# A change to a kernel

A Trainium2 kernel in raw Bass. Each change is traced through the code before it is run; then its result is given, and at the end why.

## The inputs

From the reference program:

~~~python
kernel_name = 'mk_sandwich_d1_jaxref_r4_e963f2'
_drawn_inputs = setup_inputs
def setup_inputs(seed: int=0):
    np.random.seed(seed)
    _w = jnp.asarray
    def _L0_attn_setup():
        import jax, jax.numpy as jnp
        import numpy as np
        NUM_HEADS = 32
        HIDDEN = 512
        HEAD_DIM = HIDDEN // NUM_HEADS
        BATCH = 2
        SEQ = 512
        STD = 0.02
        def _split_heads(x):
            b, s, _ = x.shape
            return x.reshape(b, s, NUM_HEADS, HEAD_DIM).transpose(0, 2, 1, 3)
        key = jax.random.key(seed)
        ks = jax.random.split(key, 9)
        def w(k):
            return jax.random.normal(k, (HIDDEN, HIDDEN), dtype=jnp.float32) * STD
        return {'hidden_states': jax.random.normal(ks[0], (BATCH, SEQ, HIDDEN), dtype=jnp.float32), 'Wq': w(ks[1]), 'bq': jnp.zeros((HIDDEN,), jnp.float32), 'Wk': w(ks[2]), 'bk': jnp.zeros((HIDDEN,), jnp.float32), 'Wv': w(ks[3]), 'bv': jnp.zeros((HIDDEN,), jnp.float32), 'Wo': w(ks[4]), 'bo': jnp.zeros((HIDDEN,), jnp.float32)}
    _L0_attn_in = _L0_attn_setup()
    def _L0_ffn_setup():
        import jax, jax.numpy as jnp
        import numpy as np
        B, S, H, I = (1, 64, 512, 1536)
        def _quantized_matmul(x, w, scale):
            wq = w.astype(jnp.float8_e4m3fn).astype(x.dtype)
            y = jnp.einsum('bsi,io->bso', x, wq)
            return y * scale
        key = jax.random.key(seed)
        ks = jax.random.split(key, 7)
        return {'x': jax.random.normal(ks[0], (B, S, H), dtype=jnp.float32), 'gate_w': jax.random.normal(ks[1], (H, I), dtype=jnp.float32) * 0.02, 'up_w': jax.random.normal(ks[2], (H, I), dtype=jnp.float32) * 0.02, 'down_w': jax.random.normal(ks[3], (I, H), dtype=jnp.float32) * 0.02, 'gate_scale': jax.random.uniform(ks[4], (I,), dtype=jnp.float32, minval=0.5, maxval=1.5), 'up_scale': jax.random.uniform(ks[5], (I,), dtype=jnp.float32, minval=0.5, maxval=1.5), 'down_scale': jax.random.uniform(ks[6], (H,), dtype=jnp.float32, minval=0.5, maxval=1.5)}
    _L0_ffn_in = _L0_ffn_setup()
    _d = {'L0_attn_hidden_states': _L0_attn_in['hidden_states'], 'L0_attn_Wq': _L0_attn_in['Wq'], 'L0_attn_bq': _L0_attn_in['bq'], 'L0_attn_Wk': _L0_attn_in['Wk'], 'L0_attn_bk': _L0_attn_in['bk'], 'L0_attn_Wv': _L0_attn_in['Wv'], 'L0_attn_bv': _L0_attn_in['bv'], 'L0_attn_Wo': _L0_attn_in['Wo'], 'L0_attn_bo': _L0_attn_in['bo'], 'L0_ffn_gate_w': _L0_ffn_in['gate_w'], 'L0_ffn_up_w': _L0_ffn_in['up_w'], 'L0_ffn_down_w': _L0_ffn_in['down_w'], 'L0_ffn_gate_scale': _L0_ffn_in['gate_scale'], 'L0_ffn_up_scale': _L0_ffn_in['up_scale'], 'L0_ffn_down_scale': _L0_ffn_in['down_scale']}
    _x0 = _d['L0_attn_hidden_states']
    _d['L0_attn_hidden_states'] = jax.random.normal(jax.random.fold_in(jax.random.key(seed), 1), (8, 512, 512), dtype=_x0.dtype)
    del _x0
    return _d
def setup_inputs(seed=0):
    import zlib
    import numpy as np
    out = dict(_drawn_inputs(seed))
    spreads = {'L0_attn_bq': (0.0, 0.8),
     'L0_attn_bk': (0.0, 0.8),
     'L0_attn_bv': (0.0, 0.1),
     'L0_attn_bo': (0.0, 0.1)}
    factors = {'L0_attn_Wq': 2.875, 'L0_attn_Wk': 2.825}
    for name, (base, spread) in spreads.items():
        noise = np.random.default_rng([zlib.crc32(name.encode()), seed]).standard_normal(out[name].shape)
        drawn = base * np.exp(spread * noise) if base else spread * noise
        out[name] = jnp.asarray(drawn.astype(out[name].dtype))
    for name, factor in factors.items():
        out[name] = (out[name] * factor).astype(out[name].dtype)
    return out
~~~

## The kernel

This version passes the check below. Parts that the changes do not touch are left out, as marked.

~~~python
from contextlib import ExitStack
import concourse.bass as bass
from concourse import mybir
F32 = mybir.dt.float32
F32R = mybir.dt.float32r
F16 = mybir.dt.float16
BF16 = mybir.dt.bfloat16
I32 = mybir.dt.int32
ALU = mybir.AluOpType
ACT = mybir.ActivationFunctionType
AX = mybir.AxisListType
P = 128
NH = 32
D = 16
GH = 4
EPS = 1e-5
SETS = 4
FILL = 13 * 16
LEAD = 7
IDENT, STACKS_CLEAR, ONES, CONSTS = 2, 6, 7, 11
PRODUCTS = ((0, 0), (0, 1), (0, 2), (1, 0), (1, 1), (2, 0))
AGGR = 7
def aggregate(dve, n, T, width, stats, mean, spread, varpe, stat_done, step_done):
    dve.wait_ge(stat_done, n * T + T)
    dve.tensor_tensor(spread[:, 0, :], stats[:, :, 1], stats[:, :, 4], ALU.add).then_inc(step_done, 1)
    dve.tensor_tensor(spread[:, 1, :], stats[:, :, 1], stats[:, :, 4], ALU.subtract).then_inc(step_done, 1)
    dve.tensor_tensor(spread[:, 2, :], stats[:, :, 2], stats[:, :, 5], ALU.add).then_inc(step_done, 1)
    dve.wait_ge(step_done, n * AGGR + 2)
    dve.tensor_scalar(mean[:], spread[:, 0, :], 0.5, None, ALU.mult).then_inc(step_done, 1)
    dve.tensor_tensor(varpe[:], spread[:, 1, :], spread[:, 1, :], ALU.mult).then_inc(step_done, 1)
    dve.wait_ge(step_done, n * AGGR + 5)
    dve.scalar_tensor_tensor(varpe[:], varpe[:], width / 4.0, spread[:, 2, :], ALU.mult, ALU.add).then_inc(step_done, 1)
    dve.wait_ge(step_done, n * AGGR + 6)
    dve.tensor_scalar(varpe[:], varpe[:], 1.0 / width, EPS, ALU.mult, ALU.add).then_inc(step_done, 1)
def layer(nc, x, Wq, bq, Wk, bk, Wv, bv, Wo, bo, gate_w, up_w, down_w, gate_s, up_s, down_s, out):
    with ExitStack() as ctx:
        B, S, H = x.shape
        middle = nc.dram_tensor("middle_rows", [B + 1, S, H], F32, kind="Internal").ap()
        ident = ctx.enter_context(nc.sbuf_tensor("ident", [P, P], F32))
        with nc.Block() as block:
            shared = attention_pass(nc, ctx, block, ident, x, Wq, bq, Wk, bk, Wv, bv, Wo, bo,
                                    (gate_w, up_w, down_w), middle)
            ffn_pass(nc, ctx, block, shared, ident, middle, gate_s, up_s, down_s, out)
class Shared:
    pass
def weight_rounding(nc, ctx, gate_w, up_w, down_w):
    H, I = gate_w.shape
    KC = H // P
    F = I // P
    QF = H // P
    RAW = 8
    sb = lambda name, shape, dt=F32: ctx.enter_context(nc.sbuf_tensor(name, shape, dt))
    sem = lambda name: ctx.enter_context(nc.semaphore(name))
# ... lines 54 to 78 left out
    def load(sp, i):
        if i >= RAW:
            sp.wait_ge(summed, i - RAW + 1)
        sp.dma_start(w_raw[:, i % RAW, :], jobs[i][0]).then_inc(raw_in[i % RAW], 16)
    def add_magic(dve, i):
        dve.wait_ge(raw_in[i % RAW], (i // RAW + 1) * 16)
        if i >= 2:
            dve.wait_ge(rounded, i - 1)
        w, m = w_raw[:, i % RAW, :], w_magic[:, i % 2, :]
        dve.tensor_scalar(m.bitcast(I32), w.bitcast(I32), 0x7F800000, None, ALU.bitwise_and).then_inc(power, 1)
        dve.wait_ge(power, i + 1)
        dve.tensor_scalar(m, m, 2.0 ** -6, 1.5 * 2.0 ** 20, ALU.max, ALU.mult).then_inc(magic, 1)
        dve.wait_ge(magic, i + 1)
        dve.tensor_tensor(w_sum[:, i % 2, :], w, m, ALU.add).then_inc(summed, 1)
    def take_magic(pool, i):
        pool.wait_ge(summed, i + 1)
        if i >= 2:
            pool.wait_ge(quant, i - 1)
        pool.tensor_tensor(w_round[:, i % 2, :], w_sum[:, i % 2, :], w_magic[:, i % 2, :], ALU.subtract).then_inc(rounded, 1)
    def overflow(act, i):
        act.wait_ge(rounded, i + 1)
        if i >= 2:
            act.wait_ge(quant, i - 1)
        act.mul(w_big[:, i % 2, :], w_round[:, i % 2, :], 1.1 * 2.0 ** 119).then_inc(big, 1)
    def store(dve, i):
        dve.wait_ge(big, i + 1)
        dve.scalar_tensor_tensor(jobs[i][1], w_big[:, i % 2, :], 0.0, w_round[:, i % 2, :], ALU.mult, ALU.add).then_inc(quant, 1)
    def quantise(dve, i):
        add_magic(dve, i)
        if i >= 1:
            store(dve, i - 1)
        if i == len(jobs) - 1:
            store(dve, i)
# ... lines 112 to 116 left out
def attention_pass(nc, ctx, block, ident, x, Wq, bq, Wk, bk, Wv, bv, Wo, bo, ffn_weights, middle):
    B, S, H = x.shape
    T = S // P
    KC = H // P
    G = NH // GH
    O = G // 2
    STEPS = G * T
    turns = ExitStack()
    sb = lambda name, shape, dt=F32: turns.enter_context(nc.sbuf_tensor(name, shape, dt))
    keep = lambda name, shape, dt=F32: ctx.enter_context(nc.sbuf_tensor(name, shape, dt, side="right"))
    ps = lambda name, shape: turns.enter_context(nc.psum_tensor(name, shape, F32))
    sem = lambda name: ctx.enter_context(nc.semaphore(name))
# ... lines 129 to 133 left out
    half_mask = keep("half_mask", [P, 2])
    minus_half = keep("minus_half", [P, T])
    x_rows = sb("x_rows", [P, T, H])
    x_res = keep("x_residual", [P, 2, H])
# ... lines 138 to 144 left out
    k_st = sb("k_stack", [P, SETS * GH, S], BF16)
    probs = sb("probs", [P, 2, GH, S])
    cT_h = keep("ctxT_high", [P, O, S], F32R)
    cT_l = keep("ctxT_low", [P, O, S], F32R)
# ... lines 149 to 152 left out
    max_rest = sb("max_rest", [GH * T, P])
    norms = {n: {k: keep(f"{k}_{n}", s) for k, s in (("stats", [P, T, 6]), ("mean", [P, T]), ("spread", [P, 3, T]),
                                                   ("varpe", [P, T]), ("rstd", [P, T]))} for n in ("in", "out")}
    rot = [ps(f"maxima_scores{i}", [P, S]) for i in range(2)]
    work = ps("scores", [P, 4, S])
    cps = ps("contexts", [P, S])
    side = ps("side", [P, S])
    w_in = {n: sem(f"w{n}_in") for n in "qkvo"}
    b_in = sem("biases_in")
    w_split = sem("w_split")
    w_high = sem("w_high")
    b_scaled = sem("bias_q_scaled")
    q_scaled = sem("q_weight_scaled")
    const_a = sem("constants_made")
    const_v = sem("masks_made")
    x_in = sem("x_in")
    res_in = [sem(f"x_residual_in{i}") for i in range(2)]
    ln_stat = {n: sem(f"ln_{n}_stat") for n in ("in", "out")}
    ln_step = {n: sem(f"ln_{n}_step") for n in ("in", "out")}
    ln_rstd = {n: sem(f"ln_{n}_rstd") for n in ("in", "out")}
    xn_ready = sem("xn_ready")
    side_full = sem("side_full")
# ... lines 175 to 201 left out
    def unit(h):
        return [("t", h // GH - 1)] * (h % GH == 0 and h > 0) + [("s", h // GH, h % GH, qc) for qc in range(T)] * (h < NH)
    rot_items = [item for h in range(NH + 1) for item in unit(h)]
    rot_at = {item: i for i, item in enumerate(rot_items)}
    ROT = len(rot_items)
    assert ROT % 2 == 0
    def rot_step(n, last):
        h = n + LEAD
        if h < NH:
            return [(i, 0) for i in unit(h)]
        return [(("t", G - 1), 0)] * (h == NH) + [(i, 1) for i in unit(h - NH)] * (not last)
    ahead = [("x", t) for t in range(T)] + [("q", 0), ("k", 0), ("q", 1), ("k", 1), ("v", 0), ("v", 1), ("v", 2)]
    side_steps = {0: ("v", 3, 0, 2), 1: ("v", 3, 2, 4), 2: ("q", 2, 0, 2), 3: ("q", 2, 2, 4), 4: ("k", 2, 0, 4),
                  5: ("o", 0, 0, 4), 6: ("o", 1, 0, 4), 7: ("o", 2, 0, 4), 8: ("o", 3, 0, 4),
                  10: ("q", 3, 0, 2), 11: ("q", 3, 2, 4), 12: ("k", 3, 0, 4),
                  14: ("x", 0, 0, 4), 15: ("x", 1, 0, 4), 16: ("x", 2, 0, 4), 17: ("x", 3, 0, 4),
                  18: ("q", 0, 0, 2), 19: ("q", 0, 2, 4), 20: ("k", 0, 0, 4),
                  26: ("q", 1, 0, 2), 27: ("q", 1, 2, 4), 28: ("k", 1, 0, 4),
                  29: ("v", 0, 0, 4), 30: ("v", 1, 0, 4), 31: ("v", 2, 0, 4)}
    side_ends = {n: (what, i) for n, (what, i, _, last) in side_steps.items() if last == KC}
    side_items = ahead + [i for n, i in sorted(side_ends.items()) if i not in ahead]
    side_at = {item: i for i, item in enumerate(side_items)}
    SIDE = len(side_items)
    start = ([("x", t) for t in range(T)] + [("q", 0), ("k", 0), ("w", "o"), ("v", 0), ("v", 1), ("v", 2)]
             + [("r", h) for h in range(GH + 1)] + [("q", 1), ("k", 1)] + [("r", h) for h in range(GH + 1, LEAD)])
    start_at = {item: i for i, item in enumerate(item for item in start if item[0] not in "rw")}
    assert len(start_at) == len(ahead) and all(start_at[item] <= side_at[item] for item in ahead if item[0] == "v")
    def side_step(n, last):
        what, i, lo, hi = side_steps.get(n, (None, 0, 0, 0))
        return (None, 0, 0, 0) if last and of_next((what, i), n) else (what, i, lo, hi)
    def side_end(n, last):
        item = side_ends.get(n)
        return None if last and item and of_next(item, n) else item
    def of_next(item, n):
        return 1 if item in ahead and n >= 14 else 0
    fill_steps = {(4 * g - 11) % STEPS: g for g in range(G)}
    def filled(n, g):
        return (n * (G // SETS) + g // SETS + 1) * FILL
    def slots(g):
        s = g % SETS
        return slice(s * GH, s * GH + GH)
    turns.close()
    rounding = weight_rounding(nc, ctx, *ffn_weights)
    BEFORE = 3
    BESIDE = BEFORE + T + 1
    shared = Shared()
    shared.rounding, shared.rounded, shared.minus_half = rounding, BESIDE, minus_half
    shared.side_free, shared.side_items = side_free, B * SIDE + T
    shared.rows_out, shared.rows_before_last = rows_out, OUT0 + B * T * 16
    @block.sync
    def _(sp):
        def load_weight(n, W, slot):
            dst = probs[:, slot]
            if n == "o":
                v = W.rearrange("(o e j d) n -> j e d o n", o=O, e=2, j=GH)
                for j in range(GH):
                    for e in range(2):
                        lo = 32 * j + D * e
                        sp.dma_start(dst[lo:lo + D, :, :], v[j, e]).then_inc(w_in[n], 16)
            else:
                sp.dma_start(dst, W.rearrange("(c p) n -> p c n", p=P)).then_inc(w_in[n], 16)
        def load_x(n):
            sp.dma_start(x_rows[:], x[n % B].rearrange("(t p) h -> p t h", p=P)).then_inc(x_in, 16)
        load_weight("q", Wq, 0)
        load_weight("k", Wk, 1)
        load_x(0)
        for i, bias in enumerate((bq, bk)):
            v = bias.rearrange("(o g h d) -> g h d o", o=O, g=2, h=GH)
            for g in range(2):
                for h in range(GH):
                    rows = slice(64 * g + h, 64 * g + 64, GH)
                    sp.dma_start(b_qk[rows, i, :], v[g, h], allow_slow_non_contiguous=True).then_inc(b_in, 16)
        sp.dma_start(bv_rows[:], bv.partition_broadcast(P)).then_inc(b_in, 16)
        sp.dma_start(bo_rows[:], bo.partition_broadcast(P)).then_inc(b_in, 16)
        sp.wait_ge(w_split, 1)
        load_weight("v", Wv, 0)
        sp.wait_ge(w_split, 2)
        load_weight("o", Wo, 1)
        def fill(n, g):
            half = slice(64 * (g % 2), 64 * (g % 2) + 64)
            sp.wait_ge(qk_l, (n * O + g // 2) * 2 + 2)
            sp.dma_start(q_st[96:99, slots(g), :], k_st[112:115, slots(g), :]).then_inc(stack_in[g % SETS], 16)
            for r, (qp, kp) in enumerate(PRODUCTS):
                rows = slice(D * r, D * r + D)
                sp.dma_start(q_st[rows, slots(g), :], qkT[half, qp, :]).then_inc(stack_in[g % SETS], 16)
                sp.dma_start(k_st[rows, slots(g), :], qkT[half, 3 + kp, :]).then_inc(stack_in[g % SETS], 16)
        def max_rows(n, g):
            sp.wait_ge(max_ready, n * G + g + 1)
            for r in range(3):
                sp.dma_start(q_st[96 + r:97 + r, slots(g), :], max_part[:, g % 2, r, :]).then_inc(m_in[g % 2], 16)
        def send_rows(n, t):
            sp.wait_ge(r_ready, n * T + t + 1)
            sp.dma_start(middle[n, t * P:t * P + P, :], y[:, t, :]).then_inc(rows_out, 16)
        def load_residual(n, t):
            if t >= 2:
                sp.wait_ge(r_ready, n * T + t - 1)
            sp.dma_start(x_res[:, t % 2, :], x[(n + B - 1) % B, t * P:t * P + P, :]).then_inc(res_in[t % 2], 16)
        sp.wait_ge(const_a, STACKS_CLEAR)
        fill(0, 0)
        fill(0, 1)
        sp.wait_ge(side_full, side_at[("x", T - 1)] + 1)
        load_x(1)
        max_rows(0, 0)
        fill(0, 2)
        def turn(b, last):
            for n in range(STEPS):
                if n % T == 1:
                    rows = ((n // T + 1) // G, (n // T + 1) % G)
                    g = fill_steps[n]
                    if g % 2 == 0 and not (last and rows[0]):
                        max_rows(b + rows[0], rows[1])
                    if not (last and n >= 21):
                        sp.wait_ge(st_full, (b * STEPS + max(n - 1, 1)) * 2)
                        fill(b + (1 if n >= 21 else 0), g)
                    if g % 2:
                        max_rows(b + rows[0], rows[1])
                if n == 6:
                    load_residual(b, 0)
                    load_residual(b, 1)
                if n == 15:
                    load_residual(b, 2)
                    load_residual(b, 3)
                    send_rows(b, 0)
                    send_rows(b, 1)
                if n == 19:
                    send_rows(b, 2)
                    send_rows(b, 3)
                if n == 19 and not last:
                    sp.wait_ge(side_full, (b + 1) * SIDE + side_at[("x", T - 1)] + 1)
                    load_x(b + 2)
        with sp.Fori(0, B - 1) as b:
            turn(b, False)
        turn(B - 1, True)
        load_residual(B, 0)
        load_residual(B, 1)
        sp.wait_ge(side_free, B * SIDE)
        sp.wait_ge(qk_l, B * O * 2)
        sp.wait_ge(pv_done, PV0 + B * STEPS)
        sp.wait_ge(rot_free, B * ROT)
        sp.wait_ge(x_in, (B + 1) * 16)
        for i in range(BESIDE):
            rounding.load(sp, i)
        def last_rows():
            for t in range(T):
                if t < T - 2:
                    load_residual(B, t + 2)
                send_rows(B, t)
            sp.wait_ge(rows_out, OUT0 + (B + 1) * T * 16)
        shared.last_rows = last_rows
    @block.gpsimd
    def _(pool):
        pool.memset(ident[:], 0.0).then_inc(const_a, 1)
        pool.wait_ge(const_a, 1)
        pool.affine_select(out=ident[:], in_=ident[:], compare_op=ALU.not_equal, fill=1.0, base=0,
                           pattern=[[-1, P]], channel_multiplier=1).then_inc(const_a, 1)
        pool.memset(minus_half[:], -0.5).then_inc(const_a, 1)
        pool.memset(q_st[:], 0.0).then_inc(const_a, 1)
        pool.memset(k_st[:], 0.0).then_inc(const_a, 1)
        pool.wait_ge(const_a, 5)
        pool.memset(k_st[96:99], -1.0).then_inc(const_a, 1)
        def inverse_std(name, n):
            a = norms[name]
            pool.wait_ge(ln_step[name], (n + 1) * AGGR)
            pool.tensor_tensor(a["rstd"][:], a["varpe"][:], minus_half[:], ALU.pow).then_inc(ln_rstd[name], 1)
        def project_low(n, what, o):
            i = (n * O + o) * 2 + "qk".index(what)
            part = 3 * "qk".index(what)
            pool.wait_ge(qk_m, i + 1)
            pool.tensor_tensor(qkT[:, part + 2, :], qk_rest[:], qkT[:, part + 1, :], ALU.subtract).then_inc(qk_l, 1)
        def normalise(k, o, last_use):
            if last_use is not None:
                pool.wait_ge(side_full, last_use)
            pool.wait_ge(den_rec, k + 1)
            pool.tensor_tensor(cT_h[:, o, :], ctx_raw[:], den[:], ALU.mult).then_inc(c_h, 1)
            pool.wait_ge(c_h, k + 1)
            pool.tensor_tensor(ctx_raw[:], ctx_raw[:], den[:], ALU.mult).then_inc(c_norm, 1)
            pool.wait_ge(c_norm, k + 1)
            pool.tensor_tensor(cT_l[:, o, :], ctx_raw[:], cT_h[:, o, :].bitcast(F32), ALU.subtract).then_inc(c_l, 1)
        def add_residual(n, t):
            pool.wait_ge(yn_ready, n * T + t + 1)
            pool.wait_ge(res_in[t % 2], (n * 2 + t // 2 + 1) * 16)
            pool.tensor_tensor(y[:, t, :], y[:, t, :], x_res[:, t % 2, :], ALU.add).then_inc(r_ready, 1)
        pool.wait_ge(const_a, STACKS_CLEAR)
        inverse_std("in", 0)
        pool.memset(v_one[:], 1.0).then_inc(const_a, 1)
        for item in start:
            if item[0] in "qk":
                project_low(0, *item)
            if item == ("k", 0):
                pool.memset(cT_h[:].bitcast(F32), 0.0).then_inc(const_a, 1)
                pool.memset(cT_l[:].bitcast(F32), 0.0).then_inc(const_a, 1)
                pool.memset(ctx_raw[:], 0.0).then_inc(const_a, 1)
                pool.memset(den[:], 1.0).then_inc(const_a, 1)
        pool.wait_ge(const_a, CONSTS)
        def turn(b, last):
            for n in range(STEPS):
                if n == 1:
                    normalise(b * O, O - 1, None)
                if n % 8 == 1 and n > 1:
                    o = n // 8 - 1
                    normalise(b * O + 1 + o, o, b * SIDE + side_at[("o", T - 1)] + 1 if o == 0 else None)
                before = side_end(n - 1, last)
                if before and before[0] in "qk":
                    project_low(b + of_next(before, n - 1), *before)
                if n == 5 and not last:
                    inverse_std("in", b + 1)
                if n == 11:
                    inverse_std("out", b)
                if 13 <= n < 13 + T:
                    add_residual(b, n - 13)
        with pool.Fori(0, B - 1) as b:
            turn(b, False)
        turn(B - 1, True)
        normalise(B * O, O - 1, None)
        for i in range(BESIDE - 1):
            rounding.take_magic(pool, i)
        inverse_std("out", B)
        rounding.take_magic(pool, BESIDE - 1)
        for t in range(T):
            add_residual(B, t)
    @block.scalar
    def _(act):
        act.sem_inc(p_full, PROBS0)
        act.preload_act_table_set("natural_log_exp_and_others")
        def weight_high(n):
            i = "qkvo".index(n)
            if n == "q":
                act.wait_ge(q_scaled, 1)
            else:
                act.wait_ge(w_in[n], 128 if n == "o" else 16)
            for c in range(KC):
                src, dst = probs[:, i % 2, c, :], w_h[n][:, c, :]
                if n in "qk":
                    src = src.rearrange("p (a h d) -> p a d h", h=GH, d=D)
                    dst = dst.rearrange("p (a d h) -> p a d h", h=GH, d=D)
                act.copy(dst, src).then_inc(w_high, 1)
        for n in "qkv":
            weight_high(n)
        act.wait_ge(b_in, 16 * (4 * GH + 2))
        act.mul(b_qk[:, 0, :], b_qk[:, 0, :], float(D) ** -0.5).then_inc(b_scaled, 1)
        act.wait_ge(b_scaled, 1)
        def side_high(n, item, at):
# ... lines 444 to 454 left out
                    act.wait_ge(stack_in[g % SETS], filled(n - 1, g + G))
            part = 3 * "qk".index(what)
            act.activation(qkT[:, part, :], side[:], ACT.Identity, bias=b_qk[:, part // 3, i:i + 1]).then_inc(qk_h, 1)
        def side_middle(item, at):
            what, i = item
            if what in "qk":
                part = 3 * "qk".index(what)
                act.wait_ge(side_free, at + 1)
                act.copy(qkT[:, part + 1, :], qk_rest[:]).then_inc(qk_m, 1)
        def contexts_even(b, o):
            act.wait_ge(pv_done, PV0 + b * STEPS + (2 * o + 1) * T)
            act.wait_ge(c_l, b * O + o + 1)
            act.mul(ctx_raw[:], cps[:], half_mask[:, 0:1]).then_inc(c0_out, 1)
            act.mul(den[:], cps[:], half_mask[:, 1:2]).then_inc(c0_out, 1)
        def invert(k):
            act.wait_ge(den_sh, SHUF0 + k)
            act.activation(den[:], den[:], ACT.Ln).then_inc(den_ln, 1)
            act.wait_ge(den_ln, k + 1)
            act.activation(den[:], den[:], ACT.Exp, scale=-1.0).then_inc(den_rec, 1)
        for item in start:
            if item == ("w", "o"):
                weight_high("o")
            elif item in start_at:
                side_high(0, item, start_at[item])
                side_middle(item, start_at[item])
        act.wait_ge(const_v, 1)
        act.wait_ge(const_a, CONSTS)
        def turn(b, last):
            for n in range(STEPS):
                g, c = divmod(n, T)
                before = side_end(n - 1, last)
                if before:
                    k = b + of_next(before, n - 1)
                    side_high(k, before, k * SIDE + side_at[before])
                if n == 1:
                    invert(b * O)
                if n % 8 == 2 and n > 2:
                    invert(b * O + n // 8)
                for u in range(2):
                    act.wait_ge(st_full, (b * STEPS + n) * 2 + u + 1)
                    act.wait_ge(pv_done, PV0 + b * STEPS + n - 1)
                    act.activation(probs[:, n % 2, 2 * u:2 * u + 2, :], work[:, 2 * u:2 * u + 2, :], ACT.Exp).then_inc(p_full, 1)
                if before:
                    side_middle(before, k * SIDE + side_at[before])
                if n % 8 == 4:
                    contexts_even(b, n // 8)
        with act.Fori(0, B - 1) as b:
            turn(b, False)
        turn(B - 1, True)
        invert(B * O)
        for i in range(BESIDE):
            rounding.overflow(act, i)
    @block.vector
    def _(dve):
        dve.wait_ge(const_a, 2)
        dve.tensor_reduce(half_mask[:], ident[:].rearrange("p (j e d) -> p e j d", j=GH, e=2), AX.XY, ALU.add).then_inc(const_v, 1)
        dve.sem_inc(c1_out, ODD0)
        dve.sem_inc(den_sh, SHUF0)
        dve.wait_ge(w_in["q"], 16)
        dve.tensor_scalar(probs[:, 0], probs[:, 0], float(D) ** -0.5, None, ALU.mult).then_inc(q_scaled, 1)
        dve.wait_ge(q_scaled, 1)
        def weight_low(n):
            i = "qkvo".index(n)
            for c in range(KC):
                dve.wait_ge(w_high, i * KC + c + 1)
                src, high, dst = probs[:, i % 2, c, :], w_h[n][:, c, :].bitcast(F32), w_l[n][:, c, :]
                if n in "qk":
                    src = src.rearrange("p (a h d) -> p a d h", h=GH, d=D)
                    high, dst = (a.rearrange("p (a d h) -> p a d h", h=GH, d=D) for a in (high, dst))
                last = dve.tensor_tensor(dst, src, high, ALU.subtract)
            last.then_inc(w_split, 1)
        def stats(name, rows, t):
            dve.bn_stats(norms[name]["stats"][:, t, :], rows[:, t, :]).then_inc(ln_stat[name], 1)
        def moments(name, n):
            a = norms[name]
            aggregate(dve, n, T, H, a["stats"], a["mean"], a["spread"], a["varpe"], ln_stat[name], ln_step[name])
        def normalise(name, rows, done, n, t):
            if t == 0:
                dve.wait_ge(ln_rstd[name], n + 1)
            dve.tensor_scalar(rows[:, t, :], rows[:, t, :], norms[name]["mean"][:, t:t + 1],
                              norms[name]["rstd"][:, t:t + 1], ALU.subtract, ALU.mult).then_inc(done, 1)
        def take(n, item, b=None):
            what, i = item
            at = start_at[item] if b is None else n * SIDE + side_at[item]
            if what == "x":
                dve.wait_ge(xTh, n * T + i + 1)
                toks = slice(i * P, i * P + P)
                dve.tensor_tensor(xT_l[:, :, toks], side[:].rearrange("p (c t) -> p c t", c=KC),
                                  xT_h[:, :, toks].bitcast(F32), ALU.subtract).then_inc(side_free, 1)
            elif what == "v":
                dve.wait_ge(side_full, at + 1)
                if b is not None:
                    dve.wait_ge(pv_done, PV0 + n * STEPS + i - T + 1)
                for e in range(2):
                    dst = v_one[:, i].rearrange("p (a e j) w -> p e a j w", e=2, j=GH)[:, e, :, :, e * D:e * D + D]
                    src, bias = (a.rearrange("p (a e j d) -> p e a j d", e=2, j=GH, d=D)[:, e] for a in (side[:], bv_rows[:]))
                    dve.tensor_tensor(dst, src, bias, ALU.add).then_inc((v_half, side_free)[e], 1)
            elif what == "o":
                take_out(at, n, i)
            else:
                k = (n * O + i) * 2 + "qk".index(what)
                part = 3 * "qk".index(what)
                dve.wait_ge(qk_h, k + 1)
                if not (isinstance(k, int) and k == 0):
                    dve.wait_ge(qk_l, k)
                dve.scalar_tensor_tensor(qk_rest[:], side[:], b_qk[:, part // 3, i:i + 1], qkT[:, part, :],
                                         ALU.add, ALU.subtract).then_inc(side_free, 1)
        def take_out(at, n, t):
            dve.wait_ge(side_full, at + 1)
            dve.wait_ge(rows_out, OUT0 + n * T * 16)
            dve.tensor_tensor(y[:, t, :], side[:], bo_rows[:], ALU.add).then_inc(side_free, 1)
        def reduce_maxima(n, item):
            at = n * ROT + rot_at[item]
            bank = rot[rot_at[item] % 2]
            dve.wait_ge(rot_full, at + 1)
            if item[0] == "s":
                _, g, j, qc = item
                dve.tensor_reduce(maxima[:, g % 2, j * T + qc:j * T + qc + 1], bank[:], AX.X, ALU.max).then_inc(rot_free, 1)
                return
            g = item[1]
            k = n * G + g
            rows = bank[0:GH * T, 0:P]
            if g >= 2:
                dve.wait_ge(m_in[g % 2], (n * (G // 2) + g // 2) * 48)
            elif not (isinstance(n, int) and n == 0):
                dve.wait_ge(m_in[g % 2], (n * (G // 2)) * 48) if g == 0 else dve.wait_ge(m_in[0], (n * (G // 2) + 1) * 48)
            dve.tensor_copy(max_part[:, g % 2, 0, :], rows).then_inc(max_step, 1)
            dve.wait_ge(max_step, k * 2 + 1)
            dve.tensor_tensor(max_rest[:], rows, max_part[:, g % 2, 0, :], ALU.subtract).then_inc(rot_free, 1)
            dve.wait_ge(rot_free, at + 1)
            dve.tensor_copy(max_part[:, g % 2, 1, :], max_rest[:]).then_inc(max_step, 1)
            dve.wait_ge(max_step, k * 2 + 2)
            dve.tensor_tensor(max_part[:, g % 2, 2, :], max_rest[:], max_part[:, g % 2, 1, :], ALU.subtract).then_inc(max_ready, 1)
        def denominators_odd(b, o):
            k = b * O + o
            dve.wait_ge(pv_done, PV0 + b * STEPS + (2 * o + 2) * T)
            dve.wait_ge(c0_out, (k + 1) * 2)
            dve.scalar_tensor_tensor(den[:], cps[:], half_mask[:, 0:1], den[:], ALU.mult, ALU.add).then_inc(c1_out, 1)
        def contexts_odd(b, o):
            k = b * O + o
            dve.wait_ge(c1_out, ODD0 + k * 2 + 1)
            dve.scalar_tensor_tensor(ctx_raw[:], cps[:], half_mask[:, 1:2], ctx_raw[:], ALU.mult, ALU.add).then_inc(c1_out, 1)
        def shuffle():
            dve.stream_shuffle(den[:], den[:], [(i + D) % 32 for i in range(32)]).then_inc(den_sh, 1)
        weight_low("q")
        weight_low("k")
        dve.wait_ge(x_in, 16)
        for t in range(T):
            stats("in", x_rows, t)
        moments("in", 0)
        weight_low("v")
        for t in range(T):
            normalise("in", x_rows, xn_ready, 0, t)
        for item in start:
            if item[0] == "r":
                for i in unit(item[1]):
                    reduce_maxima(0, i)
            elif item == ("w", "o"):
                weight_low("o")
            else:
                if item == ("q", 0):
                    dve.wait_ge(b_scaled, 1)
                if item == ("v", 0):
                    dve.wait_ge(const_a, ONES)
                take(0, item)
        dve.wait_ge(const_a, CONSTS)
        def turn(b, last):
            for n in range(STEPS):
                for k, (item, later) in enumerate(rot_step(n, last)):
                    reduce_maxima(b + later, item)
                    before = side_end(n - 1, last)
                    if k == 0 and before:
                        take(b + of_next(before, n - 1), before, b)
                    if k == 1 and before and before[0] == "o":
                        dve.wait_ge(side_free, b * SIDE + side_at[before] + 1)
                        stats("out", y, before[1])
                    if n in (1, 2) and k in (1, 2) and not last:
                        t = 2 * (n - 1) + k - 1
                        if t == 0:
                            dve.wait_ge(x_in, (b + 2) * 16)
                        stats("in", x_rows, t)
                    if n == 3 and k == 1 and not last:
                        moments("in", b + 1)
                    if n in (6, 7) and k in (2, 3) and not last:
                        normalise("in", x_rows, xn_ready, b + 1, 2 * (n - 6) + k - 2)
                    if n == 10 and k == 1:
                        moments("out", b)
                    if n in (11, 12) and k in (1, 2):
                        normalise("out", y, yn_ready, b, 2 * (n - 11) + k - 1)
                    if n % 8 == 0 and n and k == 1:
                        denominators_odd(b, n // 8 - 1)
                    if n % 8 == 0 and n and k == 3:
                        contexts_odd(b, n // 8 - 1)
                    if n % 8 == 1 and n > 1 and k == 0:
                        shuffle()
            if not last:
                take(b + 1, ("v", 2), b)
            denominators_odd(b, O - 1)
            contexts_odd(b, O - 1)
            shuffle()
        with dve.Fori(0, B - 1) as b:
            turn(b, False)
        turn(B - 1, True)
        for i in range(BEFORE):
            rounding.quantise(dve, i)
        for t in range(T):
            take_out(B * SIDE + t, B, t)
            dve.wait_ge(side_free, B * SIDE + t + 1)
            stats("out", y, t)
            rounding.quantise(dve, BEFORE + t)
        moments("out", B)
        rounding.quantise(dve, BESIDE - 1)
# ... lines 667 to 669 left out
    def _(pe):
        pe.sem_inc(pv_done, PV0)
        pe.sem_inc(rows_out, OUT0)
        pe.wait_ge(const_a, IDENT)
        def product(out, left, right, first, last):
            for i, (a, c) in enumerate(((0, 0), (1, 0), (0, 1))):
                mm = pe.matmul(out, left[a], right[c], start=first and i == 0, stop=last and i == 2)
            return mm
# ... lines 678 to 714 left out
        def scores(b, n, u):
            g, c = divmod(n, T)
            pe.wait_ge(p_full, PROBS0 + (b * STEPS + n) * 2 + u - 1)
            if c == 0 and u == 0:
                pe.wait_ge(m_in[g % 2], (b * (G // 2) + g // 2 + 1) * 48)
            for j in range(2 * u, 2 * u + 2):
                s = (g % SETS) * GH + j
                mm = pe.matmul(work[:, j, :], k_st[:, s, c * P:c * P + P], q_st[:, s, :], start=True, stop=True)
            mm.then_inc(st_full, 1)
        def contexts(b, n):
            g, c = divmod(n, T)
            pe.wait_ge(p_full, PROBS0 + (b * STEPS + n + 1) * 2)
            if g == 0:
                pe.wait_ge(side_free, b * SIDE + side_at[("v", c)] + 1)
            if c == 0:
                pe.wait_ge(*((c0_out, (b * O + g // 2 + 1) * 2) if g % 2 else (c1_out, ODD0 + (b * O + g // 2) * 2)))
            for j in range(GH):
                mm = pe.matmul(cps[32 * j:32 * j + 32, :], v_one[:, c, GH * g + j, :],
                               probs[:, n % 2, j, :], start=(c == 0), stop=(c == T - 1))
            mm.then_inc(pv_done, 1)
        for item in start:
# ... lines 736 to 738 left out
            elif item in start_at:
                if item[0] in "qkv":
                    pe.wait_ge(w_split, "qkv".index(item[0]) + 1)
                for c in range(KC):
                    side_piece(start_at[item], 0, item, c)
        pe.wait_ge(w_split, 4)
        pe.wait_ge(const_a, CONSTS)
        def turn(b, last):
            for n in range(STEPS):
# ... lines 748 to 752 left out
                def quarter(k):
                    for item, nxt in items[cut[k]:cut[k + 1]]:
                        rot_item(b + nxt, item)
                def piece(k):
                    if k < len(pieces):
                        side_piece(later * SIDE + side_at[what, i], later, (what, i), pieces[k])
# ... lines 759 to 779 left out
def ffn_pass(nc, ctx, block, shared, ident, middle, gate_s, up_s, down_s, out):
    B, S, H = out.shape
    T = S // P
    KC = H // P
    rounding = shared.rounding
    gate_q, up_q, down_q = rounding.gate_q, rounding.up_q, rounding.down_q
    F = rounding.F
    XS = 1024.0
    QF = rounding.QF
    sb = lambda name, shape, dt=F32: ctx.enter_context(nc.sbuf_tensor(name, shape, dt))
    ps = lambda name, shape: ctx.enter_context(nc.psum_tensor(name, shape, F32))
    sem = lambda name: ctx.enter_context(nc.semaphore(name))
# ... lines 792 to 804 left out
    fuse_l = sb("fuse_low", [P, 2, S], F32R)
    norms = {n: {k: sb(f"{k}_{n}_ffn", s) for k, s in (("stats", [P, T, 6]), ("mean", [P, T]), ("spread", [P, 3, T]),
                                                       ("varpe", [P, T]), ("rstd", [P, T]))} for n in ("in", "out")}
    ring = ps("ring", [P, 2, 2, S])
    acc = ps("down_sums", [P, T, H])
# ... lines 810 to 813 left out
    ln_stat = {n: sem(f"ln_{n}_stat_ffn") for n in ("in", "out")}
    ln_step = {n: sem(f"ln_{n}_step_ffn") for n in ("in", "out")}
    ln_rstd = {n: sem(f"ln_{n}_rstd_ffn") for n in ("in", "out")}
    xn_ready = sem("xn_ready_ffn")
    xT_full = sem("xT_in_ring")
# ... lines 819 to 830 left out
    START = rounding.gate_up_jobs[0] + 2
    def jobs_at(f):
        lo = START + f * 3
        return range(min(lo, rounding.count), min(lo + 3, rounding.count))
    assert jobs_at(F - 1).stop == rounding.count and jobs_at(QF - 1).stop >= rounding.gate_up_jobs[1] + 2
    @block.sync
    def _(sp):
        sp.wait_ge(shared.rows_out, shared.rows_before_last)
        sp.dma_start(x_rows[:], middle[1].rearrange("(t p) h -> p t h", p=P)).then_inc(x_in, 16)
        sp.dma_start(gs_in[:], gate_s.rearrange("(f p) -> p f", p=P), allow_slow_non_contiguous=True).then_inc(s_in, 16)
        sp.dma_start(us_in[:], up_s.rearrange("(f p) -> p f", p=P), allow_slow_non_contiguous=True).then_inc(s_in, 16)
        sp.dma_start(ds_rows[:], down_s.partition_broadcast(P)).then_inc(s_in, 16)
        def load_x(n):
            sp.wait_ge(xT_full, (n + 1) * KC)
            sp.dma_start(x_rows[:], middle[(n + 1) % B + 1].rearrange("(t p) h -> p t h", p=P)).then_inc(x_in, 16)
        def end_rows(n):
            sp.dma_start(x_res[:], middle[n + 1].rearrange("(t p) h -> p t h", p=P)).then_inc(res_in, 16)
            for t in range(T):
                sp.wait_ge(r_ready, n * T + t + 1)
                sp.dma_start(out[n, t * P:t * P + P, :], y[:, t, :]).then_inc(rows_out, 16)
        for i in range(shared.rounded, START):
            rounding.load(sp, i)
        shared.last_rows()
        load_x(0)
        for i in range(START, rounding.count):
            rounding.load(sp, i)
        with sp.Fori(1, B) as b:
            load_x(b)
            end_rows(b - 1)
        end_rows(B - 1)
        sp.wait_ge(rows_out, B * T * 16)
        sp.wait_ge(x_in, (B + 1) * 16)
    @block.gpsimd
    def _(pool):
        def inverse_std(name, n):
            pool.wait_ge(ln_step[name], (n + 1) * AGGR)
            pool.tensor_tensor(norms[name]["rstd"][:], norms[name]["varpe"][:], shared.minus_half[:], ALU.pow).then_inc(ln_rstd[name], 1)
        def batch(b, first):
            for f in range(F):
                if first:
                    for i in jobs_at(f):
                        rounding.take_magic(pool, i)
                elif f == 1:
                    inverse_std("out", b - 1)
                if f == 5:
                    inverse_std("in", b + 1)
                pool.wait_ge(fh, b * F + f + 1)
                pool.tensor_tensor(fuse_l[:, f % 2, :], fuse[:, f % 2, :], fuse_h[:, f % 2, :].bitcast(F32), ALU.subtract).then_inc(fl, 1)
        inverse_std("in", 0)
        for i in range(shared.rounded, START):
            rounding.take_magic(pool, i)
        batch(0, True)
        with pool.Fori(1, B) as b:
            batch(b, False)
        inverse_std("out", B - 1)
    @block.scalar
    def _(act):
        def x_high(n):
            for c in range(KC):
                act.wait_ge(xT_full, n * KC + c + 1)
                act.mul(xT_h[:, c, :], ring[:, c // 2, c % 2, :], XS).then_inc(xTh, 1)
        def batch(b, first):
            for f in range(F):
                k = b * F + f
                if first:
                    for i in jobs_at(f):
                        rounding.overflow(act, i)
                act.wait_ge(gu_full, k * 2 + 1)
                act.activation(gate[:, f % 2, :], ring[:, f % 2, 0, :], ACT.Silu, scale=gs[:, f:f + 1]).then_inc(silu, 1)
                act.wait_ge(fused, k + 1)
                if not first or f >= 2:
                    act.wait_ge(down_done, k - 1)
                act.copy(fuse_h[:, f % 2, :], fuse[:, f % 2, :]).then_inc(fh, 1)
            x_high(b + 1)
        act.preload_act_table(ACT.Silu)
        for i in range(shared.rounded, START):
            rounding.overflow(act, i)
        act.wait_ge(s_ready, 2)
        x_high(0)
        batch(0, True)
        with act.Fori(1, B) as b:
            batch(b, False)
    @block.vector
    def _(dve):
        def stats(name, rows):
            for t in range(T):
                if name == "out":
                    dve.wait_ge(*y_at[t])
                dve.bn_stats(norms[name]["stats"][:, t, :], rows[:, t, :]).then_inc(ln_stat[name], 1)
        def moments(name, n):
            a = norms[name]
            aggregate(dve, n, T, H, a["stats"], a["mean"], a["spread"], a["varpe"], ln_stat[name], ln_step[name])
        def normalise(name, rows, done, n):
            dve.wait_ge(ln_rstd[name], n + 1)
            for t in range(T):
                dve.tensor_scalar(rows[:, t, :], rows[:, t, :], norms[name]["mean"][:, t:t + 1],
                                  norms[name]["rstd"][:, t:t + 1], ALU.subtract, ALU.mult).then_inc(done, 1)
        def add_residual(n):
            dve.wait_ge(res_in, (n + 1) * 16)
            for t in range(T):
                dve.wait_ge(yn_ready, n * T + t + 1)
                dve.tensor_tensor(y[:, t, :], y[:, t, :], x_res[:, t, :], ALU.add).then_inc(r_ready, 1)
        def x_low(n):
            for c in range(KC):
                dve.wait_ge(xTh, n * KC + c + 1)
                dve.scalar_tensor_tensor(xT_l[:, c, :], ring[:, c // 2, c % 2, :], XS, xT_h[:, c, :],
                                         ALU.mult, ALU.subtract).then_inc(xTl, 1)
        y_at = [None] * T
        def batch(b, first):
            for f in range(F):
# ... lines 941 to 960 left out
                dve.scalar_tensor_tensor(fuse[:, f % 2, :], ring[:, f % 2, 1, :], us[:, f:f + 1], gate[:, f % 2, :],
                                         ALU.mult, ALU.mult).then_inc(fused, 1)
            x_low(b + 1)
            dve.wait_ge(down_done, (b + 1) * F)
            if not first:
                dve.wait_ge(rows_out, b * T * 16)
            for t in range(T):
                dve.tensor_tensor(y[:, t, :], acc[:, t, :], ds_rows[:], ALU.mult).then_inc(y_ready, 1)
                y_at[t] = (y_ready, b * T + t + 1)
            stats("out", y)
        dve.wait_ge(s_in, 48)
        dve.tensor_scalar(gs[:], gs_in[:], 1.0 / XS, None, ALU.mult).then_inc(s_ready, 1)
        dve.tensor_scalar(us[:], us_in[:], 1.0 / XS, None, ALU.mult).then_inc(s_ready, 1)
        dve.wait_ge(x_in, 16)
        stats("in", x_rows)
# ... lines 976 to 987 left out
    def _(pe):
        def transposes(n, half, first):
            if half == 0:
                pe.wait_ge(xn_ready, (n + 1) * T)
            if not first:
                pe.wait_ge(fused, n * F - 1 + half)
            for c in (2 * half, 2 * half + 1):
                for t in range(T):
                    mm = pe.transpose(ring[:, half, c % 2, t * P:t * P + P], x_rows[:, t, c * P:c * P + P], ident[:])
                mm.then_inc(xT_full, 1)
        def gate_up(b, f, first):
            k = b * F + f
            if first and f % QF == 0:
                pe.wait_ge(rounding.quant, rounding.gate_up_jobs[f // QF])
            if f == 0:
                pe.wait_ge(xTl, (b + 1) * KC)
            elif f >= 2:
                pe.wait_ge(fused, k - 1)
            for w, weight in enumerate((gate_q, up_q)):
                for c in range(KC):
                    for i, part in enumerate((xT_h, xT_l)):
                        mm = pe.matmul(ring[:, f % 2, w, :], weight[:, c, f * P:f * P + P], part[:, c, :],
                                       start=(c == 0 and i == 0), stop=(c == KC - 1 and i == 1))
                mm.then_inc(gu_full, 1)
        def down(b, f, first):
            if first:
                pe.wait_ge(rounding.quant, rounding.down_job[f])
                if f == 0:
                    pe.wait_ge(shared.side_free, shared.side_items)
            elif f == 0:
                pe.wait_ge(y_ready, b * T)
            pe.wait_ge(fl, b * F + f + 1)
            for t in range(T):
                toks = slice(t * P, t * P + P)
                for i, part in enumerate((fuse_h, fuse_l)):
                    mm = pe.matmul(acc[:, t, :], part[:, f % 2, toks], down_q[:, f, :],
                                   start=(f == 0 and i == 0), stop=(f == F - 1 and i == 1))
            mm.then_inc(down_done, 1)
        def batch(b, first):
            for f in range(F):
                gate_up(b, f, first)
                if 0 < f < F - 1:
                    down(b, f - 1, first)
            transposes(b + 1, 0, False)
            down(b, F - 2, first)
            transposes(b + 1, 1, False)
            down(b, F - 1, first)
        transposes(0, 0, True)
        transposes(0, 1, True)
        batch(0, True)
        with pe.Fori(1, B) as b:
            batch(b, False)
_INS = ['L0_attn_hidden_states', 'L0_attn_Wq', 'L0_attn_bq', 'L0_attn_Wk', 'L0_attn_bk', 'L0_attn_Wv', 'L0_attn_bv',
        'L0_attn_Wo', 'L0_attn_bo', 'L0_ffn_gate_w', 'L0_ffn_up_w', 'L0_ffn_down_w', 'L0_ffn_gate_scale',
        'L0_ffn_up_scale', 'L0_ffn_down_scale']
def kernel(**inputs):
# ... lines 1044 to 1048 left out
    for name in _INS:
        a = np.ascontiguousarray(inputs[name])
        arrays[f"in_{name}"] = a
        args.append(nc.dram_tensor(f"in_{name}", a.shape, mybir.dt.from_np(a.dtype), kind="ExternalInput").ap())
    shape = inputs[_INS[0]].shape
    out = nc.dram_tensor("out_rows", shape, F32, kind="ExternalOutput").ap()
# ... lines 1055 to 1058 left out
~~~

## The check

Each version is built for the chip and then run in the instruction-level simulator with its race detector on. The run must end, and the outputs must be finite and agree with the reference within bounds. A version can fail by a data race, a semaphore race, a deadlock, NaN or inf, wrong values, a read of memory that it has not written, or a refusal by the build. The simulator fills memory that was never written with NaN and refuses most reads of bytes that still belong to an earlier tile. The race detector takes semaphore waits and drains, with what follows from them, as order. Queue order serves between TensorE's matmuls and transposes, except in the row-tile case below; on another engine it does not order a compute instruction's write after an earlier compute instruction's read, whatever the distance. It also counts as data races, when nothing orders them, two engines on one PSUM bank and 32-partition quadrant, reads included; two matmuls from different row tiles of one tiling mode into one bank and quadrant; and two Pool instructions in which different Q7 cores both read or both write the same 16 partitions, the cores being counted from each operand's start partition. A wait on an engine's compute instruction covers its earlier compute instructions. Most reads of SBUF or PSUM bytes last written under another tensor's name are refused, padding included.

## Change 1, to the kernel above

~~~diff
--- before.py
+++ after.py
@@ -262,9 +262,9 @@
                 sp.dma_start(dst, W.rearrange("(c p) n -> p c n", p=P)).then_inc(w_in[n], 16)
         def load_x(n):
             sp.dma_start(x_rows[:], x[n % B].rearrange("(t p) h -> p t h", p=P)).then_inc(x_in, 16)
+        load_x(0)
         load_weight("q", Wq, 0)
         load_weight("k", Wk, 1)
-        load_x(0)
         for i, bias in enumerate((bq, bk)):
             v = bias.rearrange("(o g h d) -> g h d o", o=O, g=2, h=GH)
             for g in range(2):
@@ -350,19 +350,21 @@
         shared.last_rows = last_rows
     @block.gpsimd
     def _(pool):
+        def inverse_std(name, n):
+            a = norms[name]
+            pool.wait_ge(ln_step[name], (n + 1) * AGGR)
+            pool.tensor_tensor(a["rstd"][:], a["varpe"][:], minus_half[:], ALU.pow).then_inc(ln_rstd[name], 1)
         pool.memset(ident[:], 0.0).then_inc(const_a, 1)
         pool.wait_ge(const_a, 1)
         pool.affine_select(out=ident[:], in_=ident[:], compare_op=ALU.not_equal, fill=1.0, base=0,
                            pattern=[[-1, P]], channel_multiplier=1).then_inc(const_a, 1)
         pool.memset(minus_half[:], -0.5).then_inc(const_a, 1)
+        pool.wait_ge(const_a, 3)
+        inverse_std("in", 0)
         pool.memset(q_st[:], 0.0).then_inc(const_a, 1)
         pool.memset(k_st[:], 0.0).then_inc(const_a, 1)
         pool.wait_ge(const_a, 5)
         pool.memset(k_st[96:99], -1.0).then_inc(const_a, 1)
-        def inverse_std(name, n):
-            a = norms[name]
-            pool.wait_ge(ln_step[name], (n + 1) * AGGR)
-            pool.tensor_tensor(a["rstd"][:], a["varpe"][:], minus_half[:], ALU.pow).then_inc(ln_rstd[name], 1)
         def project_low(n, what, o):
             i = (n * O + o) * 2 + "qk".index(what)
             part = 3 * "qk".index(what)
@@ -381,8 +383,6 @@
             pool.wait_ge(yn_ready, n * T + t + 1)
             pool.wait_ge(res_in[t % 2], (n * 2 + t // 2 + 1) * 16)
             pool.tensor_tensor(y[:, t, :], y[:, t, :], x_res[:, t % 2, :], ALU.add).then_inc(r_ready, 1)
-        pool.wait_ge(const_a, STACKS_CLEAR)
-        inverse_std("in", 0)
         pool.memset(v_one[:], 1.0).then_inc(const_a, 1)
         for item in start:
             if item[0] in "qk":
@@ -510,9 +510,6 @@
         dve.tensor_reduce(half_mask[:], ident[:].rearrange("p (j e d) -> p e j d", j=GH, e=2), AX.XY, ALU.add).then_inc(const_v, 1)
         dve.sem_inc(c1_out, ODD0)
         dve.sem_inc(den_sh, SHUF0)
-        dve.wait_ge(w_in["q"], 16)
-        dve.tensor_scalar(probs[:, 0], probs[:, 0], float(D) ** -0.5, None, ALU.mult).then_inc(q_scaled, 1)
-        dve.wait_ge(q_scaled, 1)
         def weight_low(n):
             i = "qkvo".index(n)
             for c in range(KC):
@@ -596,15 +593,17 @@
             dve.scalar_tensor_tensor(ctx_raw[:], cps[:], half_mask[:, 1:2], ctx_raw[:], ALU.mult, ALU.add).then_inc(c1_out, 1)
         def shuffle():
             dve.stream_shuffle(den[:], den[:], [(i + D) % 32 for i in range(32)]).then_inc(den_sh, 1)
-        weight_low("q")
-        weight_low("k")
         dve.wait_ge(x_in, 16)
         for t in range(T):
             stats("in", x_rows, t)
         moments("in", 0)
-        weight_low("v")
+        dve.wait_ge(w_in["q"], 16)
+        dve.tensor_scalar(probs[:, 0], probs[:, 0], float(D) ** -0.5, None, ALU.mult).then_inc(q_scaled, 1)
         for t in range(T):
             normalise("in", x_rows, xn_ready, 0, t)
+        dve.wait_ge(q_scaled, 1)
+        for n in "qkv":
+            weight_low(n)
         for item in start:
             if item[0] == "r":
                 for i in unit(item[1]):
~~~

### Trace

1. Hunks in order.
- SP: `load_x(0)` moves ahead of the q and k weight loads; touches `x_rows`, `x_in`, `probs`, `w_in`.
- Pool: `inverse_std("in", 0)` moves ahead of the `q_st`/`k_st` memsets, behind a new `pool.wait_ge(const_a, 3)`; touches `minus_half`, `rstd`, `varpe`, `ln_step`, `ln_rstd`.
- Pool: `pool.wait_ge(const_a, STACKS_CLEAR)` is removed from in front of `pool.memset(v_one[:], 1.0)`; touches `const_a`.
- DVE: the scaling of `probs[:, 0]` leaves the top with its waits on `w_in["q"]` and `q_scaled`.
- DVE: the order becomes stats, moments, scaling, normalise, wait on `q_scaled`, then `weight_low` for q, k, v.

2. SP order. The three loads write `x_rows`, `probs[:, 0]` and `probs[:, 1]` and count on `x_in`, `w_in["q"]`, `w_in["k"]`. The destinations are disjoint and each has its own semaphore. `load_x(1)` stays behind `sp.wait_ge(side_full, side_at[("x", T - 1)] + 1)`, so `x_in` reaches 16 only through the first load.

3. A cycle? DVE moments need `x_in` 16 and raise `ln_step["in"]` to 7. Pool needs `const_a` 3 and `ln_step` 7, then raises `ln_rstd` to 1. DVE scaling needs `w_in["q"]` 16; normalise needs `ln_rstd` 1. ACT `weight_high("q")` needs `q_scaled` 1 and brings `w_high` to 4; k brings it to 8. `weight_low("q")` gives `w_split` 1, SP loads Wv, ACT brings `w_high` to 12, and `weight_low("v")` waits for 9 to 12. Every link runs forward. The PE start lines are partly left out; the printed waits on `w_split` 1, 2, 3 are all reached before the DVE `start` loop.

4. `minus_half`. Increments on `const_a`: ident memset 1, `affine_select` 2, `minus_half` memset 3. At `pool.wait_ge(const_a, 3)` only these three are issued, so the value 3 means the memset has finished. `varpe` is covered by `pool.wait_ge(ln_step[name], (n + 1) * AGGR)`, value 7. The read is ordered.

5. `probs[:, 0]`. The scaling writes in place after `w_in["q"]` 16. ACT reads after `act.wait_ge(q_scaled, 1)`, DVE after the moved `dve.wait_ge(q_scaled, 1)`. SP overwrites the slot with Wv after `sp.wait_ge(w_split, 1)`, which follows the waits on `w_high` 1 to 4. In-place normalise of `x_rows` follows the stats through `stat_done`, `ln_step`, `ln_rstd`. No access here is loose.

6. The removed wait. The rest of the Pool stream: `q_st` memset 4, `k_st` memset 5, `pool.wait_ge(const_a, 5)`, `pool.memset(k_st[96:99], -1.0)` as number 6, `pool.memset(v_one[:], 1.0)` as number 7. These agree with `STACKS_CLEAR` 6 and `ONES` 7; four more memsets give `CONSTS` 11. Before the change, a wait for 6 and `inverse_std` stood between numbers 6 and 7. Now the two are issued back to back.

7. Can `sp.wait_ge(const_a, STACKS_CLEAR)` be met by the wrong increment? The Trainium skill, GPSIMD Engine Reference, warns that a Q7 core begins the next instruction once its own share is done, while others may still write. It also states that an instruction completes only when all eight cores have signalled, idle ones included. The check states that a wait on an engine's compute instruction covers its earlier compute instructions. All increments of `const_a` come from Pool, so the count 6 is tied to the sixth instruction and 7 to the seventh. No increment from another engine or a DMA enters the count. The semaphore suspicion closes on that rule.

8. Neighbours on Pool: do different cores write the same 16 partitions? `k_st[96:99]` starts at partition 96, and the check counts cores from the operand's start partition, so core 0 writes partitions 96 to 98. `v_one` is indexed `v_one[:, i]` and is fed from `side[:]`, 128 partitions; its declaration is left out. Its memset starts at partition 0, so partitions 96 to 111 fall to core 6. The check counts as a data race two Pool instructions in which different cores both write the same 16 partitions; that rule names partitions, not bytes, so distinct tensors do not close it.

9. What orders the pair? `pool.wait_ge(const_a, 5)` separates the `k_st[96:99]` memset from the full memsets before it. After it, only the wait for 6 separated it from the next full-partition write. That line is gone, and no wait or drain stands between numbers 6 and 7. The next Pool wait, `pool.wait_ge(qk_m, i + 1)`, comes after both. Cores 0 and 6 therefore write the group 96 to 111 unordered.

10. Remaining neighbours. `inverse_std` followed by the `q_st` and `k_st` memsets: all operands start at partition 0, so each group keeps its core, and the tensors differ. The SP reader of the stacks still waits on `STACKS_CLEAR`. No allocation or shape changes.

11. Weighing. Steps 2 to 5 and 7 close; no deadlock or value fault appears. The fault of steps 8 and 9 lies in program order in the prologue and is present on every schedule. The forecast is a data race between `pool.memset(k_st[96:99], -1.0)` and `pool.memset(v_one[:], 1.0)`.

Verdict before the run: it fails with a data race (chance of passing: 14 in 100).

### Result

The version failed with a data race.

~~~text
RaceCondition: Serialization hazard (Pool instruction with Q7 core 0 writing SBUF partitions 96-111 then Pool instruction with Q7 core 6 writing SBUF partitions 96-111): the earlier instruction is Pool instruction #12 and engine Pool is only synchronized with Pool instructions through #11 when the current instruction issues; two Q7 cores both reading, or both writing, the same 16 SBUF partitions at the same time can corrupt data and hang the Pool engine (seen on trn2 hardware). Make the Pool engine wait for the earlier instruction's completion before it issues the current one.
Earlier instruction:
I-592 :  PL Memset wait:S[constants_made]>=5 out=[dt.bfloat16@k_stack_set+786432:[[8192, 3], [1, 8192]]] mode=Const constant=49024  update:S[constants_made]++1
Current instruction:
I-593 :  PL Memset out=[dt.float32@v_one_set:[[4096, 128], [1, 4096]]] mode=Const constant=1065353216  update:S[constants_made]++1
~~~

## Trying a fix

Steps 8 and 9 found it: instruction #12, I-592, is `pool.memset(k_st[96:99], -1.0)` on core 0, and I-593 is `pool.memset(v_one[:], 1.0)` with core 6 on partitions 96-111. The removed wait for `STACKS_CLEAR` set it off; a wait between them is needed.

~~~diff
--- before.py
+++ after.py
@@ -384,4 +384,5 @@
             pool.wait_ge(res_in[t % 2], (n * 2 + t // 2 + 1) * 16)
             pool.tensor_tensor(y[:, t, :], y[:, t, :], x_res[:, t % 2, :], ALU.add).then_inc(r_ready, 1)
+        pool.wait_ge(const_a, STACKS_CLEAR)
         pool.memset(v_one[:], 1.0).then_inc(const_a, 1)
         for item in start:
~~~

The sixth increment of `const_a` belongs to the `k_st[96:99]` memset, so the wait holds `v_one` until core 0 has finished. All six increments are issued earlier on Pool, so no cycle arises, and `ONES` and `CONSTS` stay 7 and 11. The early `inverse_std` and the new DVE order remain. The remaining risk is a second fault in the moved prologue, partly hidden by left-out lines; the printed waits cover its reads and writes. Chance of passing: 92 in 100.

The patched version passed the check.

The run confirms that the wait orders the pair and that no second fault appears in the simulator; the patched version was not run on a chip. The patch cures the fault. It gives up only the overlap of the `k_st[96:99]` and `v_one` memsets, and it keeps the early `inverse_std("in", 0)`, the SP order and the DVE order. No hunk was run alone.

## Why change 1 failed

The rule comes from the check: two Pool instructions in which different Q7 cores both read or both write the same 16 partitions need an order between them, such as a wait on the first one's completion, even across different tensors. In the passing kernel `pool.wait_ge(const_a, STACKS_CLEAR)` protected the two memsets.

The message says such an overlap can corrupt data and hang Pool on trn2 hardware. The Trainium skill, GPSIMD Engine Reference, confirms that consecutive Pool instructions are no barrier between cores. No chip run is shown.

The trace in hindsight. Steps 8 and 9 decided it and hold. Step 8 inferred 128 partitions for `v_one` without its left-out declaration; the message's `[[4096, 128], [1, 4096]]` confirms it. Step 3 rested partly on the left-out PE start lines. The patched version passed, which settles in the simulator the doubts of steps 2 to 5 and 10: no deadlock or second fault. It does not test step 7, whose doubt about the count of 6 arises only while that wait is missing; the failing run reported no semaphore race, but it stopped at the hazard above.

To carry over. When a Pool instruction is moved and a wait leaves with it, check which Pool instructions become neighbours. Where their operands start at different partitions, as `k_st[96:99]` and `v_one` do, count the cores from each operand's own start. If different cores both read or both write the same 16 partitions, even in different tensors, the later instruction must be ordered behind the completion of the earlier one, whichever of the two starts at partition 0 and whether or not others stand between them.
